# A change to a kernel

A Trainium2 kernel in raw Bass. Each change is traced through the code before it is run; then its result is given, and at the end why.

## The inputs

From the reference program:

~~~python
kernel_name = 'mk_xattn_ffn_d1_seqx_r8_5e5af0'
~~~

The reference program's inputs, by name, type and shape:

~~~text
x: float32 [1, 1024, 128]
ctx_768: float32 [1, 6404, 96]
L0_xattn_Wq: float32 [128, 128]
L0_xattn_bq: float32 [128]
L0_xattn_Wk: float32 [96, 128]
L0_xattn_bk: float32 [128]
L0_xattn_Wv: float32 [96, 128]
L0_xattn_bv: float32 [128]
L0_xattn_Wo: float32 [128, 128]
L0_xattn_bo: float32 [128]
L0_ffn_alpha: float32 []
L0_ffn_w_gate: float32 [128, 8]
L0_ffn_b_gate: float32 [8]
L0_ffn_W1m: float32 [128, 512]
L0_ffn_b1m: float32 [512]
L0_ffn_W2m: float32 [512, 128]
L0_ffn_b2m: float32 [128]
L0_ffn_W1e: float32 [8, 128, 512]
L0_ffn_b1e: float32 [8, 512]
L0_ffn_W2e: float32 [8, 512, 128]
L0_ffn_b2e: float32 [8, 128]
~~~

## The kernel

This version passes the check below. Parts that the changes do not touch are left out, as marked.

~~~python
from contextlib import ExitStack
import concourse.bass as bass
from concourse import mybir
import math
F32, F32R, BF16, I32, U32 = mybir.dt.float32, mybir.dt.float32r, mybir.dt.bfloat16, mybir.dt.int32, mybir.dt.uint32
ALU, ACT, AX = mybir.AluOpType, mybir.ActivationFunctionType, mybir.AxisListType
P = 128
NQ, C, CK, NK = 1024, 128, 96, 6404
H, D = 16, 8
E, HID, TOPK = 8, 512, 2
SCALE = float(D) ** -0.5
CLAMP, EPS = 10000.0, 1e-5
SAFE_RANGE = 60.0
SAFE_SCORE = 0.999 * CLAMP
QT = NQ // P
FULL = NK // P
TAIL = NK - FULL * P
BANK = 512
KCH = -(-NK // BANK)
NHALF = NQ // BANK
GH = 4
NG = H // GH
QUAD = P // GH
PARTS = 2
SLOTS = PARTS * PARTS
assert SLOTS * D == QUAD and GH * QUAD == P
NSEG = 10
SEG_T = FULL // NSEG
SEG_C = SEG_T * P
NSB = 2
CPT = 3
QSCALE = SCALE / (4.0 * math.log(2.0))
ESCALE = 4.0 * math.log(2.0)
V9 = D + 1
VCH = -(-(FULL + 1) // 4)
FFN_LOADS = 10
CTX_AT = [0, 4, 12, 24, 37, FULL]
V_ORDER = [0, KCH // 2] + [c for c in range(1, VCH) if c != KCH // 2]
NPR = 4
BO_BANK = 3 + (KCH - 3) % 3
FLAG_AHEAD = 3
BOUND_AT = 4
CB = HID // P
MIX_BANK = 5
NORM_GAP = 2
EPI_AT = [2, 4, 8, 10, 11, 12, 13]
D_GAP = 6
EPI_BANK = 1
OUT_TILES = [(0, QT // 2), (QT // 2, 3 * QT // 4), (3 * QT // 4, QT)]
ALPHA_COL = C + (E + 1) * CB
assert FULL % NSEG == 0
MAGIC = 1.5 * 2.0 ** 21 + 0.25 * 383
C5 = 1.3595107320097566
R0 = 0.7929909
A1, B1 = 0.17040694762516811, 1.272584845263978
A2, B2 = -1.1993498695574036, 0.7288907538224542
PASSES = [(g, half) for half in range(NHALF) for g in range(NG)]
NP = len(PASSES)
LAST_OF_HALF = [max(p for p, (_, h) in enumerate(PASSES) if h == half) for half in range(NHALF)]
D_PLAN = [
]
DKT = [[kt for p, kt, _, _ in D_PLAN if p == q] for q in range(NP)]
STEPS = [(p, kt) for p in range(NP) for kt in range(FULL + 1) if kt not in DKT[p]]
CHUNKS = [(n, j) for n, (_, kt) in enumerate(STEPS) for j in (range(GH) if kt < FULL else [None])]
NT = len(CHUNKS) // CPT
assert len(CHUNKS) % CPT == 0
STEP_TILE = [max(c for c, (m, _) in enumerate(CHUNKS) if m == n) // CPT for n in range(len(STEPS))]
PASS_END = [max(STEP_TILE[n] for n, (p, _) in enumerate(STEPS) if p == q) for q in range(NP)]
VALUES = sorted([(t, 0, n) for n, t in enumerate(STEP_TILE)] + [(v, 1, d) for d, (_, _, _, v) in enumerate(D_PLAN)])
VALUES_PASS = [STEPS[i][0] if kind == 0 else D_PLAN[i][0] for _, kind, i in VALUES]
VALUES_OF_PASS = [[i for i, q in enumerate(VALUES_PASS) if q == p] for p in range(NP)]
assert VALUES_PASS == sorted(VALUES_PASS)
VALUES_OF_D = {i: n for n, (_, kind, i) in enumerate(VALUES) if kind == 1}
SPARE = sorted([(t, "score", GH * d + j) for d, (_, _, at, _) in enumerate(D_PLAN) for j, t in enumerate(at)]
               + [(PASS_END[p] + NORM_GAP, "tokens", p) for p in range(NP - 1)])
SPARE_OF = {(kind, i): n for n, (_, kind, i) in enumerate(SPARE)}
D_ROWS = [GH * d + j for d in range(len(D_PLAN)) for j in range(GH)]
def values_through(t):
    last = max(CHUNKS[CPT * t + m][0] for m in range(CPT))
    return max(n for n, (_, kind, i) in enumerate(VALUES) if kind == 0 and i == last) + 1
def tile_of_segment(p, s):
    return max(c for c, (n, _) in enumerate(CHUNKS)
               if STEPS[n][0] == p and (STEPS[n][1] < FULL and STEPS[n][1] // SEG_T == s)) // CPT
def spare_of_segment(p, s):
    return max([SPARE_OF["score", GH * d + GH - 1] + 1 for d, (q, kt, _, _) in enumerate(D_PLAN)
                if q == p and kt // SEG_T == s], default=0)
def pass_at(t):
    return min(p for p in range(NP) if t <= PASS_END[p])
def pv_bank(p):
    return p % 2
def seg_cols(s):
    return s * SEG_C, (s + 1) * SEG_C if s < NSEG - 1 else NK
def build(nc, x, ctx, wq, bq, wk, bk, wv, bv, wo, bo, alpha, w_gate, b_gate, w1m, b1m, w2m, b2m,
          w1e, b1e, w2e, b2e, out):
    k_dram = nc.dram_tensor("k_dram", (H, PARTS, D, NK), F32, kind="Internal").ap()
    q_dram = nc.dram_tensor("q_dram", (H, PARTS, D, NQ), F32, kind="Internal").ap()
    with ExitStack() as stack:
        def sb(name, shape, dt=F32):
            return stack.enter_context(nc.sbuf_tensor(name, shape, dt))
        def sem(name):
            return stack.enter_context(nc.semaphore(name))
        ident = sb("ident", [P, P])
        ones = sb("ones", [P, P])
        hmask = sb("hmask", [P, H])
        xres = sb("xres", [P, QT, C])
        xn = sb("xn", [P, QT, C])
        xnT = sb("xnT", [C, NQ])
        qT = sb("qT", [C, NQ])
        bob = sb("bob", [P, C])
        bqc = sb("bqc", [C, 1])
        bqs = sb("bqs", [C, 1])
        bkc = sb("bkc", [C, 1])
        wq_sb = sb("wq_sb", [C, C])
        wk_sb = sb("wk_sb", [CK, C])
        wv_sb = sb("wv_sb", [CK + 1, C])
        wo_sb = sb("wo_sb", [C, C])
        stats = sb("stats", [P, QT, 6])
        mv = sb("mv", [P, QT, 2])
        rstd = sb("rstd", [P, 4, QT])
        region_ctx = sb("region_ctx", [P, FULL * CK])
        ctx_sb = region_ctx[:, :].rearrange("p (t c) -> p t c", t=FULL)
        pre = region_ctx[:, 2 * TOPK * HID:2 * TOPK * HID + CB * BANK].rearrange("p (c n) -> p c n", c=CB)
        w1s = region_ctx[:, 0:TOPK * HID].rearrange("p (e n) -> p e n", e=TOPK)
        w2s = region_ctx[:, TOPK * HID:2 * TOPK * HID].rearrange("p (e c n) -> p e c n", e=TOPK, c=CB)
        ctx_tail = sb("ctx_tail", [TAIL, CK])
        region_ctxT = sb("region_ctxT", [P, FULL * P + QUAD])
        ctxT = region_ctxT[0:CK + 1, 0:NK]
        tailT = sb("tailT", [CK + 1, P])
        region_kT = sb("region_kT", [P, NK])
        kT = region_kT
        oraw = region_kT[:, 0:2 * BANK].rearrange("p (b n) -> p b n", b=2)
        dbuf = region_kT[:, 2 * BANK:12 * BANK].rearrange("p (b n) -> p b n", b=5)
        du, df, dq = dbuf[:, 0:2, :], dbuf[:, 2:4, :], dbuf[:, 4, :]
        rden = sb("rden", [P, QT, GH])
        scratch = sb("scratch", [1, 1])
        kparts = sb("kparts", [P, 2, PARTS, SEG_C + TAIL], F32R)
        region_k = sb("region_k", [P, FULL * P])
        kst = region_k[:, :].bitcast(F32R)
        ktail = sb("ktail", [P, NG, P], F32R)
        srow = region_ctxT[:, 0:NK]
        v9 = sb("v9", [P, FULL + 1, H, V9])
        v9_flat = v9[:, :, :, :].rearrange("p t h m -> p t (h m)")
        dres = sb("dres", [P, 2, GH * BANK])
        neq = region_ctx[:, 0:NK // 2].bitcast(BF16)
        xn_flat = xn[:, :, :].rearrange("p t c -> p (t c)")
        q_abs = xn_flat
        att_tok = xn
        attT = xnT
        qparts = region_k[:, 0:PARTS * NQ].bitcast(F32R).rearrange("p (a n) -> p a n", a=PARTS)
        vtail = sb("vtail", [P, NG, P])
        qst = sb("qst", [P, NG, NQ], F32R)
        hid = [region[:, 0:CB * NQ].rearrange("p (c n) -> p c n", c=CB) for region in (region_kT[:, 2 * BANK:], region_ctxT)]
        ksum = sb("ksum", [P, KCH + NHALF])
        kmax = sb("kmax", [P, KCH])
        kcol = sb("kcol", [P, 8])
        bounds = sb("bounds", [P, 2 * H])
        gcol = sb("gcol", [2 * H, NHALF + 1])
        grow = sb("grow", [1, 4])
        flag = sb("flag", [1, 1], I32)
        w1m_sb = sb("w1m_sb", [C, HID])
        w2m_sb = sb("w2m_sb", [P, CB, C])
        b1rows = sb("b1rows", [(E + 1) * CB, P])
        b1T = sb("b1T", [P, (E + 1) * CB])
        b1s = sb("b1s", [P, TOPK, CB])
        b2rows = sb("b2rows", [1, 3, C])
        wg = sb("wg", [C, E])
        bg = sb("bg", [1, E])
        msum = sb("msum", [C, 4])
        gate = sb("gate", [1, 12, E])
        topi = sb("topi", [1, 8], U32)
        mix = sb("mix", [1, 4])
        mixb = sb("mixb", [P, 3])
        bsum = sb("bsum", [1, 3, C])
        powers = sb("powers", [P, QT // 2 + 1])
        ebias = sb("ebias", [P, 1])
        euler = sb("euler", [1, E])
        qm = sb("qm", [C, P])
        pT = sb("pT", [P, 2, P])
        gen = sb("gen", [P, 8])
        vmean = sb("vmean", [P, 2, C])
        probs = region_ctxT[:, 0:NPR * CPT * BANK].rearrange("p (b n) -> p b n", b=NPR)
        ps = [stack.enter_context(nc.psum_tensor(f"ps{i}", [P, CPT * BANK], F32)) for i in range(NSB)]
        po = [stack.enter_context(nc.psum_tensor(f"po{i}", [P, BANK], F32)) for i in range(NHALF)]
        def bank(i, rows=P, cols=BANK):
            return ps[i // CPT][0:rows, i % CPT * BANK:i % CPT * BANK + cols]
        x_in, wk_in, wts_in, wv_in, tail_in, ffn_in = (sem(n) for n in ("x_in", "wk_in", "wts_in", "wv_in", "tail_in", "ffn_in"))
        ctx_in = [sem(f"ctx_in{i}") for i in range(len(CTX_AT) - 1)]
        const_zero, const_ready, pads_ready, vones_ready = sem("const_zero"), sem("const_ready"), sem("pads_ready"), sem("vones_ready")
        dve_step, fast_step, gen_step, gen_loop_step, tail_step = (sem(n) for n in ("dve_step", "fast_step", "gen_step", "gen_loop_step", "tail_step"))
        var_ready, std_ready, xn_ready = sem("var_ready"), sem("std_ready"), sem("xn_ready")
        xnT_psum, xnT_ready, q_psum, q_ready = sem("xnT_psum"), sem("xnT_ready"), sem("q_psum"), sem("q_ready")
        ctxT_psum, ctxT_ready, tailT_ready = sem("ctxT_psum"), sem("ctxT_ready"), sem("tailT_ready")
        k_psum, k_ready, v_psum, v_done = sem("k_psum"), sem("k_ready"), sem("v_psum"), sem("v_done")
        kparts_ready = sem("kparts_ready")
        kparts_stored = [sem("kparts_stored0"), sem("kparts_stored1")]
        qparts_ready, qparts_stored = sem("qparts_ready"), sem("qparts_stored")
        qst_in = [sem(f"qst_in{g}") for g in range(NG)]
        ktail_in = sem("ktail_in")
        q_abs_ready = sem("q_abs_ready")
        bounds_ready, bound_psum, gcol_ready, grow_psum, flag_ready = (sem(n) for n in ("bounds_ready", "bound_psum", "gcol_ready", "grow_psum", "flag_ready"))
        kst_in = [sem(f"kst_in{s}") for s in range(NSEG)]
        bqs_ready, vtail_ready, powers_ready = sem("bqs_ready"), sem("vtail_ready"), sem("powers_ready")
        spare_psum, spare_taken, d_step, d_ready = sem("spare_psum"), sem("spare_taken"), sem("d_step"), sem("d_ready")
        pre_psum, pre_taken, main0_ready = sem("pre_psum"), sem("pre_taken"), sem("main0_ready")
        bsumb_psum, bsumb_taken = sem("bsumb_psum"), sem("bsumb_taken")
        scores_ready, exp_ready, pv_done, o_taken = sem("scores_ready"), sem("exp_ready"), sem("pv_done"), sem("o_taken")
        tok_psum, tok_taken = sem("tok_psum"), sem("tok_taken")
        table_step = sem("table_step")
        rows_psum, attention_done = sem("rows_psum"), sem("attention_done")
        attT_psum, attT_ready = sem("attT_psum"), sem("attT_ready")
        gq_ready, gs_psum, gs_copied, gs_shifted, gexp_ready, gpT_psum, gpT_ready, go_done, gfin_psum, gfin_ready = (
            sem(n) for n in ("gq_ready", "gs_psum", "gs_copied", "gs_shifted", "gexp_ready", "gpT_psum", "gpT_ready", "go_done", "gfin_psum", "gfin_ready"))
        y_psum, y_taken, logit_psum, exp_gate, topk_ready, mix_ready, mixb_psum, mixb_taken = (
            sem(n) for n in ("y_psum", "y_taken", "logit_psum", "exp_gate", "topk_ready", "mix_ready", "mixb_psum", "mixb_taken"))
        experts_in, w2_scaled, hid_psum, hid_ready, ffn2_done, bsum_ready, b1s_ready, rows_taken = (
            sem(n) for n in ("experts_in", "w2_scaled", "hid_psum", "hid_ready", "ffn2_done", "bsum_ready", "b1s_ready", "rows_taken"))
        msum_ready, ffn_psum, res_ready, out_stored = sem("msum_ready"), sem("ffn_psum"), sem("res_ready"), sem("out_stored")
        block = stack.enter_context(nc.Block())
        def store_k(sp, s):
            a, b = seg_cols(s)
            sp.wait_ge(kparts_ready, s + 1)
            for part in range(PARTS):
                sp.dma_start(k_dram[:, part, :, a:b],
                             kparts[:, s % 2, part, 0:b - a].bitcast(F32)).then_inc(kparts_stored[s % 2], 16)
        def load_k(sp, p, s):
            a, b = seg_cols(s)
            if p == 0:
                sp.wait_ge(kparts_stored[s % 2], 16 * PARTS * (s // 2 + 1))
            b = min(b, FULL * P)
            for j in range(GH):
                rows = k_dram[GH * PASSES[p][0] + j, :, :, a:b].rearrange("a d n -> (a d) n")
                for r in range(PARTS):
                    at = QUAD * j + PARTS * D * r
                    sp.dma_start(region_k[at:at + PARTS * D, a:b], rows).then_inc(kst_in[s], 16)
        def load_k_tail(sp):
            sp.wait_ge(kparts_stored[(NSEG - 1) % 2], 16 * PARTS * ((NSEG - 1) // 2 + 1))
            sp.wait_ge(pads_ready, 3)
            for g in range(NG):
                for j in range(GH):
                    rows = k_dram[GH * g + j, :, :, FULL * P:NK].rearrange("a d n -> (a d) n")
                    for r in range(PARTS):
                        at = QUAD * j + PARTS * D * r
                        sp.dma_start(ktail[at:at + PARTS * D, g, QUAD * j:QUAD * j + TAIL].bitcast(F32), rows).then_inc(ktail_in, 16)
        def load_q(sp, g):
            for j in range(GH):
                for m in range(PARTS):
                    for r in range(PARTS):
                        at = QUAD * j + D * (PARTS * m + r)
                        sp.dma_start(qst[at:at + D, g, :].bitcast(F32), q_dram[GH * g + j, m, :, :]).then_inc(qst_in[g], 16)
        def evac_ctxT(act, c):
            a, b = c * BANK, min((c + 1) * BANK, NK)
            act.wait_ge(ctxT_psum, c + 1)
            act.activation(ctxT[0:CK, a:b], bank(c % 3, CK, b - a), ACT.Copy).then_inc(ctxT_ready, 1)
        def evac_k(act, c):
            a, b = c * BANK, min((c + 1) * BANK, NK)
            act.wait_ge(k_psum, c + 1)
            act.activation(kT[:, a:b], bank(3 + c % 3, P, b - a), ACT.Copy,
                           accum_out=ksum[:, c:c + 1]).then_inc(k_ready, 1)
        def evac_v(act, nth):
            c = V_ORDER[nth]
            n = min(4, FULL + 1 - 4 * c)
            act.wait_ge(v_psum, nth + 1)
            act.activation(v9[:, 4 * c:4 * c + n, :, 0:D], po[nth % 2][:, 0:n * P].rearrange("p (t h d) -> p t h d", h=H, d=D),
                           ACT.Copy).then_inc(v_done, 1)
# ... lines 265 to 353 left out
        def _(act):
# ... lines 355 to 393 left out
            with act.Else():
                with act.Fori(0, H) as h:
                    with act.Fori(0, QT) as t:
                        act.wait_ge(gs_shifted, h * QT + t + 1)
                        act.activation(srow[:, :], srow[:, :], ACT.Exp, bias=gen[:, 1:2],
                                       accum_out=gen[:, 2:3]).then_inc(gexp_ready, 1)
            act.wait_ge(pre_taken, CB)
            act.activation(hid[0][:, :, 0:BANK], pre[:, :, :], ACT.Gelu_apprx_tanh).then_inc(main0_ready, 1)
            def hidden(n):
                e, r = (0, CB + n) if n < CB else divmod(n + CB, CB * NHALF)
                half, cb = divmod(r, CB)
                act.wait_ge(hid_psum, n + 1)
                if e == 1 and r == 0:
                    act.wait_ge(b1s_ready, 1)
                if e == 2 and r == 0:
                    act.wait_ge(ffn2_done, 1)
                bias = b1T[:, E * CB + cb:E * CB + cb + 1] if e == 0 else b1s[:, e - 1, cb:cb + 1]
                act.activation(hid[e % 2][:, cb, half * BANK:(half + 1) * BANK], bank(n % 4),
                               ACT.Gelu_apprx_tanh, bias=bias).then_inc(hid_ready, 1)
# ... lines 413 to 417 left out
        def _(dve):
            v = nc.vector
            def chain(step):
                count = [0]
                def link(ins):
                    count[0] += 1
                    ins.then_inc(step, 1)
                    dve.wait_ge(step, count[0])
                return link
            link = chain(dve_step)
            def statistics(tiles, link):
                for t in tiles:
                    last = v.bn_stats(stats[:, t, :], xres[:, t, :])
                link(last)
                for t in tiles:
                    last = v.bn_aggr(mv[:, t, :], stats[:, t, :])
                link(last)
                r = slice(tiles.start, tiles.stop)
                if tiles.stop - tiles.start == QT:
                    v.tensor_scalar(rstd[:, 0, r], mv[:, r, 1], EPS, 0.25, ALU.add, ALU.mult).then_inc(var_ready, 1)
                else:
                    v.tensor_scalar(rstd[:, 0, r], mv[:, r, 1], EPS, None, ALU.add).then_inc(var_ready, 1)
            def scale_rows(tiles):
                for t in tiles:
                    v.tensor_scalar(xn[:, t, :], xres[:, t, :], mv[:, t, 0:1], rstd[:, 3, t:t + 1],
                                    ALU.subtract, ALU.mult).then_inc(xn_ready, 1)
            def refine(tiles, link):
                r = slice(tiles.start, tiles.stop)
                dve.wait_ge(std_ready, 1)
                link(v.reciprocal(rstd[:, 2, r], rstd[:, 1, r]))
                link(v.tensor_tensor(rstd[:, 3, r], rstd[:, 0, r], rstd[:, 2, r], ALU.mult))
                link(v.tensor_tensor(rstd[:, 2, r], rstd[:, 3, r], rstd[:, 1, r], ALU.add))
                link(v.reciprocal(rstd[:, 3, r], rstd[:, 2, r]))
# ... lines 451 to 459 left out
            def range_k(c):
                a, b = c * BANK, min((c + 1) * BANK, NK)
                dve.wait_ge(k_ready, c + 1)
                return v.tensor_reduce(kmax[:, c:c + 1], kT[:, a:b], AX.X, ALU.max, apply_absolute_value=True)
            def split_q():
                dve.wait_ge(q_ready, NHALF)
                v.tensor_copy(qparts[:, 0, :], qT[:, :]).then_inc(qparts_ready, 1)
                dve.wait_ge(qparts_ready, 1)
                v.tensor_tensor(qparts[:, 1, :], qT[:, :], qparts[:, 0, :].bitcast(F32), ALU.subtract).then_inc(qparts_ready, 1)
            def split_k(s, link):
                a, b = seg_cols(s)
                part = kparts[:, s % 2, :, 0:b - a]
                if s >= 2:
                    dve.wait_ge(kparts_stored[s % 2], 16 * PARTS * (s // 2))
                link(v.tensor_copy(part[:, 0, :], kT[:, a:b]))
                v.tensor_tensor(part[:, 1, :], kT[:, a:b], part[:, 0, :].bitcast(F32), ALU.subtract).then_inc(kparts_ready, 1)
# ... lines 476 to 512 left out
            def residual(n, y, link):
                r = slice(halves[n].start, halves[n].stop)
                dve.wait_ge(y_psum, n + 1)
                v.tensor_tensor(xres[:, r, :], y.rearrange("p (t c) -> p t c", c=C), xres[:, r, :], ALU.add).then_inc(y_taken, 1)
                dve.wait_ge(y_taken, n + 1)
                statistics(halves[n], link)
            def take_first_attT():
                dve.wait_ge(attT_psum, 1)
                v.tensor_copy(attT[:, 0:BANK], po[EPI_BANK][:, :]).then_inc(attT_ready, 1)
            def first_half_main(link):
# ... lines 523 to 530 left out
                for cb in range(CB):
                    dve.wait_ge(pre_psum, cb + 1)
                    v.tensor_scalar(pre[:, cb, :], po[EPI_BANK][:, :], b1T[:, E * CB + cb:E * CB + cb + 1], None,
                                    ALU.add).then_inc(pre_taken, 1)
            def add_bo(link):
                dve.wait_ge(rows_taken, 1)
                v.tensor_scalar(w2m_sb[:, :, :], w2m_sb[:, :, :], mixb[:, 0:1], None, ALU.mult).then_inc(w2_scaled, 1)
                for t in range(QT):
                    last = v.tensor_tensor(xres[:, t, :], xres[:, t, :], bob[:, :], ALU.add)
                link(last)
            dve.wait_ge(flag_ready, 1)
            safe = dve.value_load(flag[0:1, 0:1], min_val=0, max_val=1)
            with dve.If(safe != 0):
# ... lines 544 to 553 left out
                def normalise(p, tok):
                    g, half = PASSES[p]
                    tok4 = tok.rearrange("p (t j m) -> p t j m", j=GH, m=QUAD)
                    tiles = slice(halves[half].start, halves[half].stop)
                    n = tiles.stop - tiles.start
                    flink(v.reciprocal(rden[:, tiles, :], tok4[:, :, :, D]))
                    return v.tensor_tensor(att_tok[:, tiles, g * GH * D:(g + 1) * GH * D].rearrange("p t (j d) -> p t j d", j=GH),
                                           tok4[:, :, :, 0:D],
                                           rden[:, tiles, :].unsqueeze(3).broadcast_to([P, n, GH, D]), ALU.mult)
                def take_sums(p):
                    dve.wait_ge(pv_done, VALUES_OF_PASS[p][-1] + 1)
                    v.tensor_copy(oraw[:, p % 2, :], po[pv_bank(p)][:, :]).then_inc(o_taken, 1)
# ... lines 566 to 568 left out
                def d_count(key, ins):
                    d_done[0] += 1
                    d_mark[key] = d_done[0]
                    ins.then_inc(d_step, 1)
                def split_exponent(c, n):
                    i, m = divmod(c, 2)
                    part = slice(m * BANK, (m + 1) * BANK)
                    src = po[1 - pv_bank(pass_at(SPARE[n][0]))][:, :]
                    dve.wait_ge(spare_psum, n + 1)
                    d_count(("u", c), v.tensor_scalar(du[:, i % 2, part], src, MAGIC, None, ALU.add))
                    pair_until(i - 1, 1 + 3 * m)
                    dve.wait_ge(d_step, d_mark["u", c])
                    v.scalar_tensor_tensor(df[:, i % 2, part], du[:, i % 2, part], MAGIC, src,
                                           ALU.subtract, ALU.subtract).then_inc(spare_taken, 1)
                    pair_until(i - 1, 3 + 3 * m)
                def pair_until(i, stage):
# ... lines 585 to 589 left out
                    while d_stage[i] < stage:
# ... lines 591 to 607 left out
                        else:
                            dve.wait_ge(d_step, d_mark["p2", i])
                            v.scalar_tensor_tensor(res, f, R0, res, ALU.subtract, ALU.mult).then_inc(d_ready, 1)
                for n, (_, kind, i) in enumerate(SPARE):
                    if kind == "score":
                        split_exponent(i, n)
                        if n + 1 == len(SPARE) or SPARE[n + 1][0] > SPARE[n][0] + D_GAP:
                            pair_until((i + 1) // 2 - 1, 6)
                    else:
# ... lines 617 to 619 left out
                        ins.then_inc(spare_taken, 1)
                        if i == LAST_OF_HALF[0]:
                            first_half_main(flink)
                take_sums(NP - 1)
# ... lines 624 to 642 left out
                        def lstep(ins, n):
                            ins.then_inc(gen_loop_step, 1)
                            dve.wait_ge(gen_loop_step, nth * 8 + n)
# ... lines 646 to 654 left out
                            dve.wait_ge(gpT_psum, nth * (FULL + 1) + kt + 1)
                            if kt >= 2:
                                dve.wait_ge(go_done, nth * (FULL + 1) + kt - 1)
                            v.tensor_copy(pT[0:rows, kt % 2, :], ps[0][0:rows, (kt % 2) * BANK:(kt % 2) * BANK + P]).then_inc(gpT_ready, 1)
                        dve.wait_ge(go_done, (nth + 1) * (FULL + 1))
                        lstep(v.reciprocal(gen[:, 5:6], gen[:, 2:3]), 7)
                        lstep(v.tensor_scalar(xn_flat[:, bass.ds(t * C + h * D, D)], po[0][:, 0:D],
                                              gen[:, 5:6], None, ALU.mult), 8)
                v.tensor_copy(gen[:, 6:7], gen[:, 0:1]).then_inc(gfin_ready, 1)
                dve.wait_ge(gfin_psum, 1)
                glink(v.tensor_scalar(vmean[:, 0, :], po[1][:, 0:C], 1.0 / NK, None, ALU.mult))
                glink(v.tensor_scalar(gen[:, 7:8], po[0][:, 0:1], 0.5, None, ALU.is_gt))
                glink(v.tensor_scalar(vmean[:, 1, :].bitcast(U32), ones[:, :], gen[:, 7:8], None, ALU.mult))
                for t in range(QT):
                    last = v.copy_predicated(att_tok[:, t, :], vmean[:, 1, :].bitcast(U32), vmean[:, 0, :])
                last.then_inc(attention_done, NHALF)
                first_half_main(glink)
            tlink = chain(tail_step)
            dve.wait_ge(attT_psum, NHALF)
            v.tensor_copy(attT[:, BANK:NQ], bank(4)).then_inc(attT_ready, 1)
            residual(1, bank(5), tlink)
            dve.wait_ge(std_ready, 3)
            scale_rows(halves[1])
            dve.wait_ge(xnT_ready, 2 * NHALF)
            v.tensor_tensor(msum[:, 2:3], msum[:, 0:1], msum[:, 1:2], ALU.add).then_inc(msum_ready, 1)
            dve.wait_ge(logit_psum, 1)
            dve.wait_ge(ffn_in, 16 * FFN_LOADS)
            tlink(v.scalar_tensor_tensor(gate[0:1, 0, :], po[1][0:1, 0:E], 1.0 / NQ, bg[:, :], ALU.mult, ALU.add))
            tlink(v.tensor_reduce(gate[0:1, 4, 0:1], gate[0:1, 0, :], AX.X, ALU.max))
            v.tensor_scalar(gate[0:1, 1, :], gate[0:1, 0, :], gate[0:1, 4, 0:1], None, ALU.subtract).then_inc(msum_ready, 1)
            dve.wait_ge(exp_gate, 1)
            tlink(v.tensor_reduce(gate[0:1, 3, 0:1], gate[0:1, 2, :], AX.X, ALU.add))
            tlink(v.reciprocal(gate[0:1, 4, 1:2], gate[0:1, 3, 0:1]))
            tlink(v.tensor_scalar(gate[0:1, 5, :], gate[0:1, 2, :], gate[0:1, 4, 1:2], None, ALU.mult))
            tlink(v.max(gate[0:1, 6, :], gate[0:1, 5, :]))
            v.max_index(topi[:, :], gate[0:1, 6, :], gate[0:1, 5, :]).then_inc(topk_ready, 1)
            tlink(v.tensor_tensor(gate[0:1, 4, 2:3], gate[0:1, 6, 0:1], gate[0:1, 6, 1:2], ALU.add))
            tlink(v.reciprocal(gate[0:1, 4, 3:4], gate[0:1, 4, 2:3]))
            v.tensor_scalar(mix[0:1, 1:3], gate[0:1, 6, 0:TOPK], gate[0:1, 4, 3:4], gate[0:1, 7, 0:1], ALU.mult, ALU.mult).then_inc(mix_ready, 1)
            dve.wait_ge(topk_ready, 1)
            for e in range(TOPK):
                i = dve.value_load(topi[0:1, e:e + 1], min_val=0, max_val=E - 1)
                last = v.tensor_copy(b1s[:, e, :], b1T[:, bass.ds(i * CB, CB)])
            last.then_inc(b1s_ready, 1)
            dve.wait_ge(mixb_psum, 1)
            v.tensor_copy(mixb[:, 1:3], bank(MIX_BANK)[:, 0:TOPK]).then_inc(mixb_taken, 1)
            dve.wait_ge(mixb_taken, 1)
            dve.wait_ge(experts_in, 16 * 3 * TOPK)
            for e in range(TOPK):
                v.tensor_scalar(w2s[:, e, :, :], w2s[:, e, :, :], mixb[:, 1 + e:2 + e], None, ALU.mult).then_inc(w2_scaled, 1)
            dve.wait_ge(mix_ready, 1)
            tlink(v.tensor_scalar(bsum[0:1, 1, :], b2rows[0:1, 0, :], mix[0:1, 0:1], None, ALU.mult))
            tlink(v.scalar_tensor_tensor(bsum[0:1, 2, :], b2rows[0:1, 1, :], mix[0:1, 1:2], bsum[0:1, 1, :], ALU.mult, ALU.add))
            v.scalar_tensor_tensor(bsum[0:1, 0, :], b2rows[0:1, 2, :], mix[0:1, 2:3], bsum[0:1, 2, :], ALU.mult, ALU.add).then_inc(bsum_ready, 1)
            dve.wait_ge(bsumb_psum, 1)
            for n in range(NHALF):
                r = slice(halves[n].start, halves[n].stop)
                v.tensor_tensor(xres[:, r, :], xres[:, r, :], bank(MIX_BANK)[:, P:2 * P].unsqueeze(1).broadcast_to([P, QT // 2, C]),
                                ALU.add).then_inc(bsumb_taken, 1)
            dve.wait_ge(bsumb_taken, NHALF)
            for n, (t0, t1) in enumerate(OUT_TILES):
                dve.wait_ge(ffn_psum, n + 1)
                v.tensor_tensor(xn[:, t0:t1, :], [po[0], po[1], bank(4)][n][:, 0:(t1 - t0) * P].rearrange("p (t c) -> p t c", c=C),
                                xres[:, t0:t1, :], ALU.add).then_inc(res_ready, 1)
        @block.tensor
        def _(pe):
            mm, tr = nc.tensor.matmul, nc.tensor.transpose
            pe.wait_ge(const_ready, 3)
            def ctx_transpose(c):
                if c >= 3:
                    pe.wait_ge(ctxT_ready, c - 2)
                dst, at = bank(c % 3, CK), 0
                for t in range(4 * c, min(4 * c + 4, FULL)):
                    pe.wait_ge(ctx_in[sum(t >= b for b in CTX_AT[1:])], 16)
                    last = tr(dst[:, at:at + P], ctx_sb[:, t, :], ident[:, :])
                    at += P
                if c == KCH - 1:
                    pe.wait_ge(tail_in, 16)
                    last = tr(dst[:, at:at + TAIL], ctx_tail[:, :], ident[0:TAIL, 0:TAIL])
                last.then_inc(ctxT_psum, 1)
            def project_k(c):
                a, b = c * BANK, min((c + 1) * BANK, NK)
                pe.wait_ge(ctxT_ready, c + 1)
                if c >= 3:
                    pe.wait_ge(k_ready, c - 2)
                mm(bank(3 + c % 3, P, b - a), wk_sb[:, :], ctxT[0:CK, a:b], start=True, stop=True).then_inc(k_psum, 1)
            def project_v(nth):
                c = V_ORDER[nth]
                if nth >= 2:
                    pe.wait_ge(v_done, nth - 1)
                for t in range(4 * c, min(4 * c + 4, FULL + 1)):
                    if t == FULL:
                        pe.wait_ge(tailT_ready, 1)
                    lhsT = ctxT[:, t * P:(t + 1) * P] if t < FULL else tailT[:, :]
                    last = mm(po[nth % 2][:, (t % 4) * P:(t % 4 + 1) * P], lhsT, wv_sb[:, :], start=True, stop=True)
                last.then_inc(v_psum, 1)
            for c in range(3):
                ctx_transpose(c)
            pe.wait_ge(wk_in, 16)
            project_k(0)
            ctx_transpose(3)
            project_k(1)
            for n in range(NHALF):
                for t in range(n * QT // 2, (n + 1) * QT // 2):
                    pe.wait_ge(xn_ready, t + 1)
                    last = tr(po[n][:, (t % 4) * P:(t % 4 + 1) * P], xn[:, t, :], ident[:, :])
                last.then_inc(xnT_psum, 1)
            ctx_transpose(4)
            project_k(2)
            pe.wait_ge(wts_in, 48)
            for n in range(NHALF):
                pe.wait_ge(xnT_ready, n + 1)
                mm(po[n][:, :], wq_sb[:, :], xnT[:, n * BANK:(n + 1) * BANK], start=True, stop=True).then_inc(q_psum, 1)
            for c in range(3, KCH):
                if c + 2 < KCH:
                    ctx_transpose(c + 2)
                project_k(c)
            pe.wait_ge(ffn_in, 16 * FFN_LOADS)
            pe.wait_ge(k_ready, KCH - 2)
            rows = bank(BO_BANK)
            mm(rows[:, 0:C], ones[0:1, :], bsum[0:1, 0, :], start=True, stop=True)
            mm(rows[:, ALPHA_COL:ALPHA_COL + 1], ones[0:1, :], mix[0:1, 3:4], start=True, stop=True)
            tr(rows[:, C:C + (E + 1) * CB], b1rows[:, :], ident[0:(E + 1) * CB, 0:(E + 1) * CB]).then_inc(rows_psum, 1)
            pe.wait_ge(wv_in, 32)
            pe.wait_ge(pads_ready, 2)
            pe.wait_ge(q_abs_ready, NHALF)
            for c in range(VCH):
                if c == VCH - FLAG_AHEAD:
                    pe.wait_ge(rows_taken, 1)
                    pe.wait_ge(flag_ready, 1)
                    safe = pe.value_load(flag[0:1, 0:1], min_val=0, max_val=1)
                project_v(c)
                if c == BOUND_AT:
                    pe.wait_ge(bounds_ready, 2)
                    for n in range(NHALF):
                        last = mm(ps[0][0:2 * H, n * BANK:(n + 1) * BANK], bounds[:, :], q_abs[:, n * BANK:(n + 1) * BANK], start=True, stop=True)
                    last.then_inc(bound_psum, 1)
                if c == BOUND_AT + 4:
                    pe.wait_ge(gcol_ready, 1)
                    mm(ps[0][0:1, 0:2 * H], gcol[:, 1:2], ident[0:2 * H, 0:2 * H], start=True, stop=True)
                    mm(ps[0][0:1, BANK:BANK + 1], kcol[:, 4:5], ones[:, 0:1], start=True, stop=True).then_inc(grow_psum, 1)
            def att_transpose(n, dst):
                for i, t in enumerate(range(n * QT // 2, (n + 1) * QT // 2)):
                    last = tr(dst[:, i * P:(i + 1) * P], att_tok[:, t, :], ident[:, :])
                last.then_inc(attT_psum, 1)
            def project_out(n, dst):
                pe.wait_ge(attT_ready, n + 1)
                for i, t in enumerate(range(n * QT // 2, (n + 1) * QT // 2)):
                    last = mm(dst[:, i * P:(i + 1) * P], attT[:, t * P:(t + 1) * P], wo_sb[:, :], start=True, stop=True)
                last.then_inc(y_psum, 1)
            def xn_transpose(n, dst):
                pe.wait_ge(xn_ready, QT + (n + 1) * QT // 2)
                for i, t in enumerate(range(n * QT // 2, (n + 1) * QT // 2)):
                    last = tr(dst[:, i * P:(i + 1) * P], xn[:, t, :], ident[:, :])
                last.then_inc(xnT_psum, 1)
            def first_main(cb):
                if cb == 0:
                    pe.wait_ge(xnT_ready, NHALF + 1)
                else:
                    pe.wait_ge(pre_taken, cb)
                mm(po[EPI_BANK][:, :], w1m_sb[:, cb * P:(cb + 1) * P], xnT[:, 0:BANK], start=True, stop=True).then_inc(pre_psum, 1)
            with pe.If(safe != 0):
                seen = set()
                def scores(dst, p, kt, j):
                    g, half = PASSES[p]
                    queries = slice(half * BANK, (half + 1) * BANK)
                    if ("q", g) not in seen:
                        seen.add(("q", g))
                        pe.wait_ge(qst_in[g], 16 * GH * SLOTS)
                    if kt == FULL:
                        if "tail" not in seen:
                            seen.add("tail")
                            pe.wait_ge(ktail_in, 16 * NG * GH * PARTS)
                        return mm(dst, ktail[:, g, :], qst[:, g, queries], start=True, stop=True)
                    if (p, kt // SEG_T) not in seen:
                        seen.add((p, kt // SEG_T))
                        pe.wait_ge(kst_in[kt // SEG_T], 16 * GH * PARTS * (p + 1))
                    r = slice(QUAD * j, QUAD * (j + 1))
                    return mm(dst, kst[r, kt * P:(kt + 1) * P], qst[r, g, queries], start=True, stop=True)
                def score_tile(t):
                    if t >= NSB:
                        pe.wait_ge(exp_ready, t - NSB + 1)
                    for m in range(CPT):
                        n, j = CHUNKS[CPT * t + m]
                        last = scores(ps[t % NSB][:, m * BANK:(m + 1) * BANK], *STEPS[n], j)
                    last.then_inc(scores_ready, 1)
                def spare_job(n):
                    t, kind, i = SPARE[n]
                    if n:
                        pe.wait_ge(spare_taken, n)
                    if kind == "tokens":
                        pe.wait_ge(o_taken, i + 1)
                        dst = po[1 - pv_bank(i + 1)]
                        for a in range(QT // 2):
                            last = tr(dst[:, a * P:(a + 1) * P], oraw[:, i % 2, a * P:(a + 1) * P], ident[:, :])
                    else:
                        d, j = divmod(i, GH)
                        p, kt, _, _ = D_PLAN[d]
                        last = scores(po[1 - pv_bank(pass_at(t))][:, :], p, kt, j)
                    last.then_inc(spare_psum, 1)
                def values_step(n):
                    t, kind, i = VALUES[n]
                    p = VALUES_PASS[n]
                    kt = STEPS[i][1] if kind == 0 else D_PLAN[i][1]
                    first, last_one = n == VALUES_OF_PASS[p][0], n == VALUES_OF_PASS[p][-1]
                    dst = po[pv_bank(p)]
                    if first and p >= 1:
                        used = sum(at <= t for at, _, _ in SPARE)
                        if used:
                            pe.wait_ge(spare_taken, used)
                        if p >= 2:
                            pe.wait_ge(o_taken, p - 1)
                        if p == LAST_OF_HALF[0] + 2:
                            pe.wait_ge(pre_taken, CB)
                    if kt == FULL:
                        c = CHUNKS.index((i, None))
                        tile, m = divmod(c, CPT)
                        if p == 0:
                            pe.wait_ge(vtail_ready, GH)
                        last = mm(dst[:, :], vtail[:, PASSES[p][0], :], probs[:, tile % NPR, m * BANK:(m + 1) * BANK],
                                  start=first, stop=last_one, skip_group_check=True)
                    else:
                        if kind == 1:
                            pe.wait_ge(d_ready, 2 * (i + 1))
                        for j in range(GH):
                            if kind == 0:
                                tile, m = divmod(CHUNKS.index((i, j)), CPT)
                                src = probs[:, tile % NPR, m * BANK:(m + 1) * BANK]
                            else:
                                src = dres[:, i % 2, j * BANK:(j + 1) * BANK]
                            last = mm(dst[QUAD * j:QUAD * j + V9, :], v9[:, kt, GH * PASSES[p][0] + j, :], src,
                                      start=first, stop=last_one, skip_group_check=True)
                    last.then_inc(pv_done, 1)
                pe.wait_ge(v_done, VCH)
                pe.wait_ge(vones_ready, 1)
                for t in range(NSB):
                    score_tile(t)
                epilogue = PASS_END[LAST_OF_HALF[0]] + NORM_GAP
                for t in range(NT):
                    if t + NSB < NT:
                        score_tile(t + NSB)
                    for n, (at, _, _) in enumerate(SPARE):
                        if at == t:
                            spare_job(n)
                    if t == epilogue + EPI_AT[0]:
                        pe.wait_ge(spare_taken, SPARE_OF["tokens", LAST_OF_HALF[0]] + 1)
                        att_transpose(0, po[EPI_BANK])
                    if t == epilogue + EPI_AT[1]:
                        project_out(0, po[EPI_BANK])
                    if t == epilogue + EPI_AT[2]:
                        xn_transpose(0, po[EPI_BANK])
                    if t - epilogue in EPI_AT[3:]:
                        first_main(EPI_AT.index(t - epilogue) - 3)
                    pe.wait_ge(exp_ready, t + 1)
                    for n, (at, _, _) in enumerate(VALUES):
                        if at == t:
                            values_step(n)
                pe.wait_ge(o_taken, NP)
                for a in range(QT // 2):
                    last = tr(bank(0)[:, a * P:(a + 1) * P], oraw[:, (NP - 1) % 2, a * P:(a + 1) * P], ident[:, :])
                last.then_inc(tok_psum, 1)
            with pe.Else():
                with pe.Fori(0, H) as h:
                    with pe.Fori(0, QT) as t:
                        nth = h * QT + t
                        pe.wait_ge(gq_ready, nth + 1)
                        for c in range(KCH):
                            a, b = c * BANK, min((c + 1) * BANK, NK)
                            if c >= 2:
                                pe.wait_ge(gs_copied, nth * KCH + c - 1)
                            mm(ps[1][:, (c % 2) * BANK:(c % 2) * BANK + b - a], qm[:, :], kT[:, a:b], start=True, stop=True).then_inc(gs_psum, 1)
                        pe.wait_ge(gexp_ready, nth + 1)
                        for kt in range(FULL + 1):
                            rows = P if kt < FULL else TAIL
                            if kt >= 2:
                                pe.wait_ge(gpT_ready, nth * (FULL + 1) + kt - 1)
                            tr(ps[0][0:rows, (kt % 2) * BANK:(kt % 2) * BANK + P], srow[:, kt * P:kt * P + rows], ident[:, :]).then_inc(gpT_psum, 1)
                            pe.wait_ge(gpT_ready, nth * (FULL + 1) + kt + 1)
                            mm(po[0][:, 0:D], pT[0:rows, kt % 2, :], v9_flat[0:rows, kt, bass.ds(h * V9, D)],
                               start=(kt == 0), stop=(kt == FULL)).then_inc(go_done, 1)
                pe.wait_ge(gfin_ready, 1)
                mm(po[0][:, 0:1], ones[:, :], gen[:, 6:7], start=True, stop=True)
                for kt in range(FULL + 1):
                    rows = P if kt < FULL else TAIL
                    last = mm(po[1][:, 0:C], ones[0:rows, :], v9[0:rows, kt, :, 0:D], start=(kt == 0), stop=(kt == FULL))
                last.then_inc(gfin_psum, 1)
                pe.wait_ge(attention_done, NHALF)
                att_transpose(0, po[EPI_BANK])
                project_out(0, po[EPI_BANK])
                xn_transpose(0, po[EPI_BANK])
                for cb in range(CB):
                    first_main(cb)
            pe.wait_ge(attention_done, NHALF)
            att_transpose(1, bank(4))
            project_out(1, bank(5))
            def first_layer(e, steps):
                for r in steps:
                    n = e * CB * NHALF + r - CB
                    half, cb = divmod(r, CB)
                    if n >= 4:
                        pe.wait_ge(hid_ready, n - 3)
                    w = w1m_sb[:, cb * P:(cb + 1) * P] if e == 0 else w1s[:, e - 1, cb * P:(cb + 1) * P]
                    mm(bank(n % 4), w,
                       xnT[:, half * BANK:(half + 1) * BANK], start=True, stop=True).then_inc(hid_psum, 1)
            def ffn_sum(t):
                n = max(n for n, (t0, _) in enumerate(OUT_TILES) if t0 <= t)
                a = t - OUT_TILES[n][0]
                return [po[0], po[1], bank(4)][n][:, a * P:(a + 1) * P], a == 0
            def second_layer(e, half):
                if e == 0 and half == 0:
                    pe.wait_ge(main0_ready, 1)
                else:
                    pe.wait_ge(hid_ready, e * CB * NHALF + CB * half)
                pe.wait_ge(w2_scaled, e + 1)
                w2 = w2m_sb if e == 0 else w2s[:, e - 1, :, :]
                for t in range(half * QT // 2, (half + 1) * QT // 2):
                    dst, first = ffn_sum(t)
                    for cb in range(CB):
                        last = mm(dst, hid[e % 2][:, cb, t * P:(t + 1) * P], w2[:, cb, :],
                                  start=(e == 0 and cb == 0 and first), stop=(e == TOPK and cb == CB - 1), skip_group_check=True)
                    if e == TOPK and any(t == t1 - 1 for _, t1 in OUT_TILES):
                        last.then_inc(ffn_psum, 1)
                if e < TOPK and half == 1:
                    last.then_inc(ffn2_done, 1)
            second_layer(0, 0)
            xn_transpose(1, bank(4))
            pe.wait_ge(xnT_ready, 2 * NHALF)
            first_layer(0, range(CB, CB + 1))
            pe.wait_ge(msum_ready, 1)
            mm(po[1][0:1, 0:E], msum[:, 2:3], wg[:, :], start=True, stop=True).then_inc(logit_psum, 1)
            first_layer(0, range(CB + 1, CB * NHALF))
            pe.wait_ge(msum_ready, 2)
            second_layer(0, 1)
            pe.wait_ge(mix_ready, 1)
            mm(bank(MIX_BANK)[:, 0:TOPK], ones[0:1, :], mix[0:1, 1:3], start=True, stop=True).then_inc(mixb_psum, 1)
            pe.wait_ge(experts_in, 16 * 3 * TOPK)
            pe.wait_ge(b1s_ready, 1)
            first_layer(1, range(CB * NHALF))
            pe.wait_ge(mixb_taken, 1)
            pe.wait_ge(bsum_ready, 1)
            mm(bank(MIX_BANK)[:, P:2 * P], ones[0:1, :], bsum[0:1, 0, :], start=True, stop=True).then_inc(bsumb_psum, 1)
            first_layer(2, range(CB * NHALF))
            for e in range(1, TOPK + 1):
                for half in range(NHALF):
                    second_layer(e, half)
_OUT = ((1, NQ, C), "float32")
def kernel(x, ctx_768, L0_xattn_Wq, L0_xattn_bq, L0_xattn_Wk, L0_xattn_bk, L0_xattn_Wv, L0_xattn_bv, L0_xattn_Wo,
           L0_xattn_bo, L0_ffn_alpha, L0_ffn_w_gate, L0_ffn_b_gate, L0_ffn_W1m, L0_ffn_b1m, L0_ffn_W2m, L0_ffn_b2m,
           L0_ffn_W1e, L0_ffn_b1e, L0_ffn_W2e, L0_ffn_b2e):
    import numpy as np
    import concourse.bacc as bacc
    from concourse.bass_utils import run_bass_kernel_spmd
    shaped = {
        "x": x, "ctx": ctx_768, "wq": L0_xattn_Wq, "bq": np.reshape(L0_xattn_bq, (C, 1)), "wk": L0_xattn_Wk,
        "bk": np.reshape(L0_xattn_bk, (C, 1)), "wv": L0_xattn_Wv, "bv": np.reshape(L0_xattn_bv, (1, C)),
        "wo": L0_xattn_Wo, "bo": np.reshape(L0_xattn_bo, (1, C)), "alpha": np.reshape(L0_ffn_alpha, (1, 1)),
        "w_gate": L0_ffn_w_gate, "b_gate": np.reshape(L0_ffn_b_gate, (1, E)), "w1m": L0_ffn_W1m,
        "b1m": np.reshape(L0_ffn_b1m, (1, HID)), "w2m": L0_ffn_W2m, "b2m": np.reshape(L0_ffn_b2m, (1, C)),
        "w1e": L0_ffn_W1e, "b1e": L0_ffn_b1e, "w2e": L0_ffn_W2e, "b2e": L0_ffn_b2e,
    }
    nc = bacc.Bacc("TRN2", target_bir_lowering=False, num_devices=1)
    arrays, aps = {}, {}
    for name, value in shaped.items():
        a = np.ascontiguousarray(value)
        arrays[f"in_{name}"] = a
        aps[name] = nc.dram_tensor(f"in_{name}", a.shape, mybir.dt.from_np(a.dtype), kind="ExternalInput").ap()
    shape, dtype = _OUT
    out = nc.dram_tensor("result", shape, mybir.dt.from_np(np.dtype(dtype)), kind="ExternalOutput").ap()
    build(nc, **aps, out=out)
    r = run_bass_kernel_spmd(nc, [arrays], core_ids=[0])
    return r.results[0]["result"]
~~~

## The check

Each version is built for the chip and then run in the instruction-level simulator with its race detector on. The run must end, and the outputs must be finite and agree with the reference within bounds. A version can fail by a data race, a semaphore race, a deadlock, NaN or inf, wrong values, a read of memory that it has not written, or a refusal by the build. The simulator fills memory that was never written with NaN and refuses most reads of bytes that still belong to an earlier tile. The race detector takes semaphore waits and drains, with what follows from them, as order. Queue order serves between TensorE's matmuls and transposes, except in the row-tile case below; on another engine it does not order a compute instruction's write after an earlier compute instruction's read, whatever the distance. It also counts as data races, when nothing orders them, two engines on one PSUM bank and 32-partition quadrant, reads included; two matmuls from different row tiles of one tiling mode into one bank and quadrant; and two Pool instructions in which different Q7 cores both read or both write the same 16 partitions, the cores being counted from each operand's start partition. A wait on an engine's compute instruction covers its earlier compute instructions. Most reads of SBUF or PSUM bytes last written under another tensor's name are refused, padding included.

## Change 1, to the kernel above

~~~diff
--- before.py
+++ after.py
@@ -58,6 +58,30 @@
 NP = len(PASSES)
 LAST_OF_HALF = [max(p for p, (_, h) in enumerate(PASSES) if h == half) for half in range(NHALF)]
 D_PLAN = [
+    (0, 49, (22, 26, 30, 34), 47),
+    (1, 24, (38, 42, 46, 50), 67),
+    (1, 34, (54, 58, 62, 70), 83),
+    (1, 49, (74, 78, 82, 86), 99),
+    (1, 48, (90, 94, 98, 102), 115),
+    (2, 24, (106, 110, 114, 118), 129),
+    (2, 39, (122, 132, 136, 140), 153),
+    (2, 49, (144, 148, 152, 156), 169),
+    (2, 48, (160, 164, 168, 172), 185),
+    (3, 34, (176, 180, 184, 194), 207),
+    (3, 49, (198, 202, 206, 210), 223),
+    (3, 48, (214, 218, 222, 226), 239),
+    (4, 24, (230, 234, 238, 242), 254),
+    (4, 39, (246, 272, 276, 280), 293),
+    (4, 49, (284, 288, 292, 296), 309),
+    (5, 29, (300, 304, 308, 320), 333),
+    (5, 49, (324, 328, 332, 336), 349),
+    (5, 48, (340, 344, 348, 352), 365),
+    (6, 24, (356, 360, 364, 368), 380),
+    (6, 39, (372, 383, 387, 391), 404),
+    (6, 49, (395, 399, 403, 407), 420),
+    (6, 48, (411, 415, 419, 423), 436),
+    (7, 34, (427, 431, 435, 444), 457),
+    (7, 49, (448, 452, 456, 460), 466),
 ]
 DKT = [[kt for p, kt, _, _ in D_PLAN if p == q] for q in range(NP)]
 STEPS = [(p, kt) for p in range(NP) for kt in range(FULL + 1) if kt not in DKT[p]]
@@ -842,6 +866,8 @@
                     t, kind, i = SPARE[n]
                     if n:
                         pe.wait_ge(spare_taken, n)
+                        if SPARE[n - 1][1:] == ("tokens", LAST_OF_HALF[0]):
+                            pe.wait_ge(pre_taken, CB)
                     if kind == "tokens":
                         pe.wait_ge(o_taken, i + 1)
                         dst = po[1 - pv_bank(i + 1)]
~~~

### Trace

1. The diff in order.
   - Hunk 1 fills `D_PLAN` with 24 entries (pass, kt, four spare tiles, value tile). This alters `STEPS`, `CHUNKS`, `NT`, `VALUES` and `SPARE`. It turns on `du`/`df`/`dq`, `dres`, `d_step` and `d_ready`, and puts score jobs in the idle one of `po[0]`/`po[1]`.
   - Hunk 2 adds, in `spare_job`, a PE wait `pre_taken >= CB` for the job right after the token job of pass 3.

2. Constants. FULL=50, TAIL=4, NP=8, CB=4, SEG_T=5, `LAST_OF_HALF`=[3,7]. Entries per pass are 1,4,4,3,3,3,4,2. Chunks are (400-24)*4+8=1512, a multiple of 3, so NT=504 and the assert holds. Chunks per pass are 197,185,185,189,189,189,185,193. That gives `PASS_END` = 65,127,188,251,314,377,439,503. Token jobs fall at 67,129,190,253,316,379,441.

3. Is `VALUES_PASS` still sorted? The earliest D values of a pass are d1 at 67 (pass 1's first step ends at chunk 200, tile 66), d5 at 129 (chunk 385, tile 128), d12 at 254 (chunk 759, tile 253) and d18 at 380 (chunk 1137, tile 379). The latest are 115, 185, 239, 309, 365, 436 and 466, all before their pass ends. The assert holds, and each pass still starts and stops on ordinary steps.

4. Can a spare score overwrite sums not yet evacuated? The danger tiles are those after `PASS_END[p]` up to the token job: 66-67, 128-129, 189-190, 252-253, 315-316, 378-379, 440-441. The plan steps over them: 62→70, 122→132, 184→194, 246→272, 308→320, 372→383, 435→444. The token job waits `o_taken`, and the following score waits `spare_taken, n`. In the other direction, the first value step of a pass waits `spare_taken` for every spare job at or before its tile. At tile 253, pass 4 entering `po[0]` waits for the scores of 230..246 and token job 3. PE writer and DVE reader both use `pass_at` of the spare tile, so they name the same bank. Closed.

5. Row tiles. `scores` uses rows 32j..32j+31 and writes all partitions of one spare bank. Could two row tiles meet there? Each job waits for the DVE's `spare_taken` of the preceding job, which follows that job's completion. The first job, tile 22 into `po[1]`, follows `v_done >= VCH`. Closed.

6. The epilogue. It starts at 253: `po[1]` takes the transpose at 255, projection at 257, xn transpose at 261, and `first_main` at 263..266. The next spare job is tile 272, also `po[1]`. Waiting only for `spare_taken` would leave the DVE's `pre` reads unordered. The new condition matches `(253, "tokens", 3)[1:]`, so PE waits `pre_taken >= 4`. The DVE runs `first_half_main` directly after that token job, before the 272 split, and PE issued all four matmuls by 266. The wait can be met. `first_half_main` is partly left out; its printed tail increments `pre_taken` four times, after each read.

7. Will `d_ready` arrive before PE blocks on it? Pair i finishes during the split of score 2(i+1)+1, or at once when the next spare is more than 6 tiles away. d0: its last pair ends at the split of tile 42, value 47. d1: 58 against 67. d2: 78 against 83. d5: the gap from 122 to 129 is 7, so its pair is forced at 122, value 129. d12: the gap 246 to 253 is 7, forced before `first_half_main`, value 254. d13: 288 against 293. d18: the gap 372 to 379 forces it, value 380. d22: 452 against 457. d23: the last spare entry forces it at 460, value 466. The other entries have the next D's second score before their value tile as well. No cycle.

8. `dres` has two slots. D d+2 begins its first pair around its third score, so value d should be issued by then: 47<62, 67<82, 83<98, 99<114, 129<152, 207<222, 239<276, 293<308, 333<348, 404<419, 436<456. A reuse wait on `pv_done` cannot deadlock. The wait itself lies in the left-out part of `pair_until`; `VALUES_OF_D` exists for it.

9. Are the K segments loaded in time? (1,24) at 38 needs segment 4 of pass 1, free after pass 0's kt 24 (tile 33, issued at 31). (2,39) at 122: the last pass 1 reader is tile 116. (4,24) at 230: tile 222. (4,39) at 246: tile 240. (6,24) at 356: tile 348. (7,34) at 427: tile 423. `scores` waits `kst_in` with the pass count. The reload waits are left out; `spare_of_segment` supplies their D part. No load needs a later job.

10. `du` and `df` lie in `region_kT` columns 1024..5119, `dq` in 5120..6143. Could the first `du` write overtake the DVE's own reads in `split_k`? The Trainium skill's VectorE page warns against relying on same-engine order for a read after a write, and the check does not count queue order on this engine for a write after a read either. The first job is (0,49), segment 9, which needs `kst_in[9]`, hence the stores after `kparts_ready >= 10`. `spare_psum` thus orders all splits first. At the other end ACT writes `hid[0]` over the same columns after exp tile 503, whose probs slot held tile 499. The ring wait is in unseen lines; by `values_through` it covers value 466, which followed `d_ready >= 48`.

11. DVE hazards. `df` is written after the wait on mark `("u", c)`, which covers all earlier DVE reads of that `df` slot. The `du` slot was last used by pair i-2, whose printed final operation waits for `("p2", i)`. A printed final read of `f` precedes the next `u` operation and is covered too. `dq` reuse sits in left-out lines.

12. Numbers and legality. MAGIC has spacing 0.25 at 1.5·2^21, so the residue lies within ±0.125. At residue 0 the factors give -0.79299·1.27258·0.72889·1.35951 = -1.0000. 383=127+256 places a sign bit at bit 31, turning this to +1. The operations are DVE reads of one PSUM tensor and SBUF writes; `dres` is fp32 like `probs`, read with K=128. All are legal.

13. Weighing. No fault follows from the printed lines. The riskiest access is the tile 272 score into `po[1]` after the first-half layer, closed by `pe.wait_ge(pre_taken, CB)`. The D pipeline and slot reuse fit the plan's tiles, with some residual risk in unseen lines. The forecast is a pass.

Verdict before the run: it passes the check (chance of passing: 91 in 100).

### Result

The version passed the check. It also gave the right result on a Trainium2 chip.

## Why change 1 passed

A near version failed with a data race:

~~~text
PsumBankConflict: PSUM bank conflict (core 0): PE WRITE(po1) and the earlier DVE READ(po1) both use PSUM bank 7, partitions 0-31, and nothing orders them: the earlier instruction is DVE instruction #398 and engine PE is only synchronized with DVE instructions through #397.
[cut]
~~~

From that version to this one:

~~~diff
--- before.py
+++ after.py
@@ -867,4 +867,6 @@
                     if n:
                         pe.wait_ge(spare_taken, n)
+                        if SPARE[n - 1][1:] == ("tokens", LAST_OF_HALF[0]):
+                            pe.wait_ge(pre_taken, CB)
                     if kind == "tokens":
                         pe.wait_ge(o_taken, i + 1)
~~~

The change makes PE reuse `po[1]` much sooner after the first-half layer. The last `first_main` matmul is issued at tile 266 (253 + 13). The next spare job is the score at tile 272, in pass 4, so it writes `po[1]`. Its `pe.wait_ge(spare_taken, n)` reaches only the DVE's token job, which comes before `first_half_main`. `first_main` waits for `pre_taken` only up to 3, so the DVE's fourth read of `po[EPI_BANK]` stays open. `pe.wait_ge(pre_taken, CB)` closes it.

The near version lacks exactly that wait. Its message names PE WRITE(po1) against DVE READ(po1) in bank 7, with PE synchronized through #397 and the read being #398. Likely #397 and #398 are the third and fourth `pre` reads; the message does not name the source lines.

The deciding rule is that two engines on one PSUM bank and quadrant need an order. It stands in the message, and the Trainium skill's PSUM page gives the same hazard for the chip. With an empty `D_PLAN` no score job existed, and the later writes of pass 5 into `po[1]` had their own `pe.wait_ge(pre_taken, CB)` in `values_step`.

The trace in hindsight. The forecast was right. Step 6 decided it, and named the pair the near version failed on.

Step 6 is false in one detail: "Waiting only for `spare_taken` would leave the DVE's `pre` reads unordered". `first_main` already waits for `pre_taken` 1, 2 and 3, so only the fourth read was unordered, as #397 against #398 suggests.

The other counts hold on recount, among them the 1512 chunks, 504 tiles, the pass ends and the `dres` margins. Steps 8, 9, 10 and 11 rested partly on left-out waits, and step 12's product on left-out lines of `pair_until`. The simulator pass settles those for the checker; the chip run shows only a right result there.

To carry over. When a change adds jobs to a PSUM bank shared with another phase, check that the new writer waits for that phase's last reader. A chain that waits `pre_taken` before each matmul after the first leaves the final read uncovered.
